# A change to a kernel

A Trainium2 kernel in raw Bass. Each change is traced through the code before it is run; then its result is given, and at the end why.

## The inputs

From the reference program:

~~~python
kernel_name = 'mk_seq_preln_d1_jaxref_r8_18ed53'
~~~

The reference program's inputs, by name, type and shape:

~~~text
L0_attn_x: float32 [4, 512, 128]
L0_attn_W_kqv: float32 [128, 384]
L0_attn_m: float32 [16, 1, 1]
L0_ffn_Wqkv: float32 [6, 128, 3072]
L0_ffn_q_scale: float32 [6, 64]
L0_ffn_k_scale: float32 [6, 64]
L0_ffn_Wo: float32 [6, 1024, 128]
L0_ffn_ln_g: float32 [6, 128]
L0_ffn_ln_b: float32 [6, 128]
L0_ffn_W1: float32 [6, 128, 682]
L0_ffn_b1: float32 [6, 682]
L0_ffn_W2: float32 [6, 341, 128]
L0_ffn_b2: float32 [6, 128]
~~~

## The kernel

This version passes the check below. Parts that the changes do not touch are left out, as marked.

~~~python
from contextlib import ExitStack
import numpy as np
import concourse.bass as bass
from concourse import mybir
F32 = mybir.dt.float32
F32R = mybir.dt.float32r
BF16 = mybir.dt.bfloat16
ALU = mybir.AluOpType
ACT = mybir.ActivationFunctionType
AX_X = mybir.AxisListType.X
P = 128
SEQS, TOK, D = 4, 512, 128
CHUNKS = TOK // P
HEADS = 16
GLOBAL_DIM = D // HEADS
GROUP = 4
SLOT = P // GROUP
MAX_ROW = 3 * GLOBAL_DIM + 4
GROUPS = SEQS * GROUP
STEPS = 2 * CHUNKS
DEPTH = 6
DIM_HEAD = 64
INNER = HEADS * DIM_HEAD
PAIRS = INNER // P
WINDOW = 32
QK_SCALE = 8.0
HALF_P = P // 2
REACH = HALF_P + WINDOW
NEAR = CHUNKS * REACH
TILES = 2 * CHUNKS
GPB = HEADS // GROUP
HALF_HEAD = DIM_HEAD // 2
FFN = int(D * 4 * 2 / 3)
FFN_TILES = [(j * P, min(P, FFN - j * P)) for j in range(-(-FFN // P))]
NF = len(FFN_TILES)
BODIES = DEPTH * SEQS
LN_EPS = 1e-5
MASKED = -1e30
NORM_SHIFT = 20
NORM_CAP = 1e12
LN_EXP = "natural_log_exp_and_others"
V_HALF = CHUNKS
Q_PARTS = 3
V_W = 2
EXTRA = {(2, 0): 79, (2, 1): 1, (3, 0): 1, (3, 1): 1, (4, 0): 1, (4, 1): 1, (5, 0): 1, (5, 1): 1, (6, 0): 1, (6, 1): 1, (7, 0): 1, (7, 1): 1, (8, 0): 1, (8, 1): 1, (9, 0): 1, (9, 1): 1, (10, 0): 1, (10, 1): 1, (11, 0): 1, (11, 1): 1, (12, 0): 1, (12, 1): 1, (13, 0): 1, (13, 1): 1, (14, 0): 1, (14, 1): 1, (15, 0): 1, (15, 1): 1}
def rotary_constants():
    half = np.arange(0, DIM_HEAD, 2, dtype=np.float32)
    inv_freq = (1.0 / np.float32(10000.0) ** (half / DIM_HEAD)).astype(np.float32)
    t = np.arange(TOK, dtype=np.float32)
    freqs = t[:, None] * inv_freq[None, :]
    freqs = np.concatenate([freqs, freqs], -1)
    base = ((half + np.float32(0.4 * DIM_HEAD)) / np.float32(1.4 * DIM_HEAD)).astype(np.float32)
    power = ((t - TOK // 2) / np.float32(WINDOW // 2)).astype(np.float32)
    scale = base[None, :] ** power[:, None]
    scale = np.concatenate([scale, scale], -1).astype(np.float32)
    inv = np.float32(1.0) / scale
    tables = [np.cos(freqs) * scale * np.float32(QK_SCALE), np.sin(freqs) * scale * np.float32(QK_SCALE),
              np.cos(freqs) * inv, np.sin(freqs) * inv]
    return np.stack([np.tile(x[:, 0:HALF_HEAD].T, (GROUP, 1)) for x in tables], 1).astype(np.float32)
def shape_constants():
# ... lines 61 to 65 left out
    near = np.tile(np.where(seen, 0.0, MASKED), (1, CHUNKS))
    first = near.copy()
    first[:, 0:WINDOW] = MASKED
    def by_rows(a):
        return np.tile(a.reshape(2, WINDOW, -1).transpose(1, 0, 2).reshape(WINDOW, -1), (GROUP, 1))
    masks = np.concatenate([by_rows(np.eye(HALF_P)), by_rows(first), by_rows(near), np.eye(P)], 1).astype(np.float32)
    strips = [np.tile(a.reshape(GROUP, SLOT, P).transpose(1, 0, 2).reshape(SLOT, -1), (GROUP, 1))
# ... lines 73 to 95 left out
LOW_Q, LOW_K, SIGN_Q, SIGN_K, M_HI_Q, M_LO_Q, M_HI_K, M_LO_K, C_EPS, C_TINY, C_SHIFT, C_ZERO = range(12)
def build_program(nc, x, w_kqv, m, w_qkv, q_scale, k_scale, w_o, ln_g, ln_b, w_1, b_1, w_2, b_2,
                  rotary, masks, blocks, wide, out):
    with ExitStack() as ctx:
        def sb(name, shape, dt=F32):
            return ctx.enter_context(nc.sbuf_tensor(name, shape, dt))
        def sem(name):
            return ctx.enter_context(nc.semaphore(name))
        ring = [ctx.enter_context(nc.psum_tensor(f"ring{i}", [P, 2, 512], F32)) for i in range(4)]
        bank = [ring[i // 2][:, i % 2, :] for i in range(8)]
# ... lines 106 to 117 left out
        eye, mean_w, head_ones = (wide_sb[:, i * P:(i + 1) * P] for i in range(3))
        q_pos = wide_sb[:, 3 * P:3 * P + TOK]
        k_pos = wide_sb[:, 3 * P + TOK:3 * P + 2 * TOK]
        def const(i, rows=P):
            return wide_sb[0:rows, 3 * P + 2 * TOK + i:3 * P + 2 * TOK + i + 1]
# ... lines 123 to 146 left out
        sq_sum = sb("sq_sum", [P, 2, TOK])
        ss_hi = sb("ss_hi", [P, TOK], F32R)
        ss_lo = sb("ss_lo", [P, TOK], F32R)
        ones_r = sb("ones_r", [P, P], F32R)
# ... lines 151 to 231 left out
        a_og = sem("g_group_out")
        a_ot = sem("g_group_turned")
        a_inv = sem("g_sums_inverted")
        a_oe = sem("g_heads_normed")
        a_x1 = sem("g_x_residual")
        a_yt = sem("g_y_turned")
        a_state = sem("g_state_ready")
        s_xin = sem("x_in_loaded")
        s_xs = sem("xs_ready")
        s_xhi = sem("xs_hi_written")
        s_p = [sem("q_proj"), sem("k_proj")]
        s_sq = [sem("q_squared"), sem("k_squared")]
        s_ss = [sem("q_squares_summed_and_parted"), sem("k_squares_summed")]
        s_lt = [sem("q_layer_tables"), sem("k_layer_tables")]
        s_tab = [sem("q_times_tables"), sem("k_times_tables")]
        s_rot = [sem("q_rotated"), sem("k_rotated")]
        s_n2 = [sem("q_norm2"), sem("k_norm2")]
        s_ln = [sem("q_ln"), sem("k_ln")]
        s_r = [sem("q_rnorm"), sem("k_rnorm")]
        s_fin = [sem("q_final"), sem("k_final")]
        s_v = sem("v_proj")
        s_ve = sem("v_out")
        s_s = sem("scores_for_max")
        s_mx = sem("max_ready")
        s_tm = sem("max_turned")
# ... lines 257 to 287 left out
        O_BANK, TURN_BANK = bank[6], bank[7]
        def ring_order():
            order = [(1, 0, i) for i in range(1)]
            for g in range(GROUPS + 1):
                by_query = [(1, g, i) for i in range(STEPS)] if g < GROUPS else []
                by_key = [(2, g - 1, i) for i in range(STEPS)] if g > 0 else []
                rest = by_query[1:2] + [x for i in range(6) for x in by_query[2 + i:3 + i] + by_key[i:i + 1]]
                order += (by_query[0:1] if g > 0 else []) + rest + by_key[6:]
            return order
        RING = ring_order()
        PLACE = {step: at for at, step in enumerate(RING)}
# ... lines 299 to 310 left out
        TURNS = turn_order()
        NORMS = [x for x in TURNS if x[0] in "xy"]
        def ring_pair(phase, g, i):
            return ring[PLACE[phase, g, i] % 3]
        block = ctx.enter_context(nc.Block())
        @block.sync
        def _(sp):
# ... lines 318 to 328 left out
            def load_pair(l, pair):
                sp.dma_start(w_raw[:, pair % 2, :, :],
                             w_qkv[l, :, :].rearrange("d (t n) -> d t n", t=3)[:, :, pair * P:(pair + 1) * P]
                             ).then_inc(s_raw[pair % 2], 16)
            def load_wo(l):
                if not (isinstance(l, int) and l == 0):
                    sp.wait_ge(f_wb, SEQS * l)
                rows = w_o[l, :, :].rearrange("(g h x j) n -> h x j g n", g=GPB, h=GROUP, x=2)
                for h in range(GROUP):
                    for half in range(2):
                        sp.dma_start(wo_sb[h * SLOT:(h + 1) * SLOT, half::2, :], rows[h, half]).then_inc(s_wo, 16)
            def load_w1(l):
                if not (isinstance(l, int) and l == 0):
                    sp.wait_ge(s_w1s, l)
                sp.dma_start(w1_raw[:], w_1[l, :, :]).then_inc(s_w1, 16)
            def load_w2(l):
                if not (isinstance(l, int) and l == 0):
                    sp.wait_ge(f_w2, SEQS * l)
                sp.dma_start(w2_sb[:, 0:NF - 1, :], w_2[l, 0:(NF - 1) * P, :].rearrange("(a p) n -> p a n", p=P)
                             ).then_inc(s_w2, 16)
                sp.dma_start(w2_sb[0:FFN_TILES[-1][1], NF - 1, :], w_2[l, (NF - 1) * P:FFN, :]).then_inc(s_w2, 16)
            def load_input(g, s, ready=None):
                if not (isinstance(g, int) and g == 0):
                    sp.wait_ge(s_xs, g)
                if ready is not None:
                    sp.wait_ge(s_zero, 1)
                    sp.wait_ge(f_x, ready)
                sp.dma_start(x_in[0:HALF_P, :], state[0:HALF_P, s * TOK:(s + 1) * TOK]).then_inc(s_xin, 16)
                sp.dma_start(x_in[HALF_P:P, 1:TOK], state[HALF_P:P, s * TOK:(s + 1) * TOK - 1]).then_inc(s_xin, 16)
            def body(g, s, l_rest=None, l_w2=None, l_next=None, first=False, last=False):
                if l_rest is not None:
                    sp.wait_ge(f_x, g - 1)
                    load_w1(l_rest)
                    load_input(g + 1, s + 1)
                elif not last:
                    load_input(g + 1, (s + 1) % SEQS, 1 if first and s < 2 else g - 1)
                if l_w2 is not None:
                    load_w2(l_w2)
                for p in range(PAIRS):
                    if l_next is not None:
                        if p == 0:
                            sp.wait_ge(s_w, PAIRS * l_next - 1)
                            load_pair(l_next, 0)
                        if p + 1 < PAIRS:
                            sp.wait_ge(s_w, PAIRS * l_next + p)
                            load_pair(l_next, p + 1)
                    if l_rest is not None:
                        if p == 2:
                            load_wo(l_rest)
# ... lines 378 to 397 left out
            load_input(0, 0, 1)
            def layer(l, first=False, last=False):
                body(SEQS * l, 0, l_rest=None if first else l, first=first)
                body(SEQS * l + 1, 1, l_w2=None if first else l, first=first)
                body(SEQS * l + 2, 2, first=first)
                body(SEQS * l + SEQS - 1, SEQS - 1, l_next=None if last else l + 1, first=first, last=last)
# ... lines 404 to 413 left out
        PARAM_LOADS = 1 + 4 * GROUP + 3 + 2 * NF
        CONST_LOADS = 4 + 4
        @block.gpsimd
        def _(pool):
# ... lines 418 to 438 left out
            def sum_squares(n, i):
                pool.wait_ge(s_sq[i], n + 1)
                if not (isinstance(n, int) and n == 0):
                    pool.wait_ge(s_n2[i], n)
                pool.tensor_tensor(sq_sum[:, i, :], sq[:, i, 0, :], sq[:, i, 1, :], ALU.add).then_inc(s_ss[i], 1)
            def rotate(n, i, x):
                pool.wait_ge(s_tab[i], n + 1)
                rot = pool.tensor_tensor(rotated[:, i, x, :], by_cos[:, i, x, :], by_sin[:, i, 1 - x, :], ALU.add)
                if x == 1:
                    rot.then_inc(s_rot[i], 1)
            def rotary(n):
                sum_squares(n, 0)
                rotate(n, 0, 0)
                sum_squares(n, 1)
                rotate(n, 0, 1)
                rotate(n, 1, 0)
                rotate(n, 1, 1)
            HALF = D // 2
            def shift_tokens(f):
                pool.wait_ge(f_mid, f + 1)
                if not (isinstance(f, int) and f == 0):
                    pool.wait_ge(f_cen, f)
                pool.tensor_tensor(scratch[0:HALF, 1:2], zero[0:HALF, :], zero[0:HALF, :], ALU.add)
                at = (f % SEQS) * TOK
                pool.tensor_copy(x_sh[0:HALF, :], state[0:HALF, bass.ds(at, TOK)])
                pool.tensor_copy(x_sh[HALF:P, 1:TOK], state[HALF:P, bass.ds(at, TOK - 1)]).then_inc(f_sh, 1)
                pool.wait_ge(f_sh, f + 1)
            def split_w1(l):
                pool.wait_ge(s_w1, 16 * (l + 1))
                if isinstance(l, int) and l == 0:
                    pool.wait_ge(f_x, 1)
                else:
                    pool.wait_ge(f_h, 2 * NF * SEQS * l)
                pool.tensor_tensor(w1_hi[:], w1_raw[:], zero.to_broadcast([P, 2 * FFN]), ALU.add).then_inc(p_w1, 1)
                pool.wait_ge(p_w1, l + 1)
                pool.tensor_tensor(w1_lo[:], w1_raw[:], w1_hi[:].bitcast(F32), ALU.subtract).then_inc(s_w1s, 1)
            def body(g, age=2, l_next=None, last=False):
                for grp in range(GPB):
                    n = GPB * g + grp
                    if grp == 1 and age > 0:
                        shift_tokens(g - 1)
                    if not (last and grp == GPB - 1):
                        rotary(n + 1)
                        if grp == 0:
                            pool.wait_ge(s_rot[1], n + 2)
                    if l_next is not None:
                        pool.wait_ge(s_p[1], n + 1)
                        pool.wait_ge(s_v, V_HALF * (2 * g + (1 if grp < GPB // 2 else 2)))
                        for pair in (2 * grp, 2 * grp + 1):
                            split_pair(l_next, pair)
                        if grp == 0:
                            pool.wait_ge(s_w, PAIRS * l_next + 2)
            pool.wait_ge(s_const, 16 * CONST_LOADS)
            def split_group(g, k):
                j = 2 * g + k
                pool.wait_ge(a_hi, j + 1)
                pool.tensor_tensor(part_hi[:], part_hi[:], (add_q, add_k)[k][:, g % GROUP, :], ALU.add).then_inc(a_mix, 1)
                pool.wait_ge(a_mix, j + 1)
                pool.tensor_tensor(qa[:, g % GROUP, :] if k == 0 else ka[g % GROUP], part_hi[:], scaled[:], ALU.add
                                   ).then_inc(a_qk, 1)
# ... lines 499 to 503 left out
            rotary(0)
            def layer(l, first=False, last=False):
                body(SEQS * l, age=0 if first else 2)
                body(SEQS * l + 1, age=1 if first else 2)
                split_w1(l)
                body(SEQS * l + 2)
                body(SEQS * l + SEQS - 1, l_next=None if last else l + 1, last=last)
# ... lines 511 to 516 left out
        def _(pe):
            def three(dst, lhs, rhs, stop=True):
                (lh, ll), (rh, rl) = lhs, rhs
                pe.matmul(dst, lh, rh, start=True, stop=False)
                pe.matmul(dst, lh, rl, start=False, stop=False)
                return pe.matmul(dst, ll, rh, start=False, stop=True)
            pe.wait_ge(s_const, 16 * CONST_LOADS)
            def ring_free(phase, g, i):
                at = PLACE[phase, g, i]
                if at >= 3:
                    old_phase, old_g, old_i = RING[at - 3]
                    pe.wait_ge(a_max if old_phase == 1 else a_exp, STEPS * old_g + old_i + 1)
            def turn_bank_free(what, i):
                at = TURNS.index((what, i))
                if at > 0:
                    old, n = TURNS[at - 1]
                    emptied = {"x": a_xte, "qk": a_hi, "v": a_ve, "max": a_qm, "out": a_oe, "y": a_state}[old]
                    pe.wait_ge(emptied, n + 1)
            def turn_x(what, s):
                turn_bank_free(what, s)
                pe.wait_ge(a_xn, NORMS.index((what, s)) + 1)
                for c in range(CHUNKS):
                    mm = pe.transpose(TURN_BANK[:, c * P:(c + 1) * P], x_nrm[:, c, :], eye)
                mm.then_inc(a_xt if what == "x" else a_yt, 1)
            def project_values(s):
                turn_bank_free("v", s)
                for c in range(CHUNKS):
                    mm = pe.matmul(TURN_BANK[:, c * P:(c + 1) * P], xn_t[s % 2][:, c * P:(c + 1) * P],
                                   wkqv_sb[:, 2 * P:3 * P], start=True, stop=True)
                mm.then_inc(a_v, 1)
            def extra(count):
                width = TOK if count == 1 else HALF_P
                for _ in range(count):
                    pe.matmul(TURN_BANK[:, 0:width], eye16, mask_sb[:, 0:width], start=True, stop=True)
            def project_group(g, k):
                s, grp = divmod(g, GROUP)
                turn_bank_free("qk", 2 * g + k)
                extra(EXTRA.get((g, k), 0))
                if grp == 0 and k == 0:
                    pe.wait_ge(a_xte, s + 1)
                if g == 0:
                    pe.wait_ge(a_m, 1)
                pe.matmul(TURN_BANK[:], (wq_pad, wk_pad)[k][:, grp * P:(grp + 1) * P], xn_t[s % 2][:],
                          start=True, stop=True).then_inc(a_proj, 1)
            def scores_by_query(g, i):
                c, pair = divmod(i, 2)
# ... lines 563 to 577 left out
            def turn_max_rows(g):
                turn_bank_free("max", g)
                pe.wait_ge(a_max, STEPS * (g + 1))
                for c in range(CHUNKS):
                    mm = pe.transpose(TURN_BANK[:, c * P:(c + 1) * P], row_max[:, g % 2, c, :], eye)
                mm.then_inc(a_tn, 1)
# ... lines 584 to 615 left out
            def turn_group(g):
                turn_bank_free("out", g)
                pe.wait_ge(a_og, g + 1)
                for c in range(CHUNKS):
                    mm = pe.transpose(TURN_BANK[:, c * P:(c + 1) * P], o_group[:, c * P:(c + 1) * P], eye)
                mm.then_inc(a_ot, 1)
# ... lines 622 to 666 left out
            def head_rows(r):
                return slice(SLOT * r, SLOT * (r + 1))
            def half(e):
                return slice(HALF_P * e, HALF_P * (e + 1))
# ... lines 671 to 691 left out
            def max_banks_free(n, g, grp, age):
                if not (isinstance(n, int) and n == 0):
                    pe.wait_ge(s_lns, n)
                if grp == 1:
                    if age > 0:
                        pe.wait_ge(f_mid, g)
                    if age > 1:
                        pe.wait_ge(f_gelu, NF * g - NF - 1)
                if grp == 2 and age > 1:
                    pe.wait_ge(f_he, NF * g - NF - 1)
            def keys_banks_free(n, g, grp, age, nxt):
                if grp == 0:
                    pe.wait_ge(s_ve, V_HALF * (2 * g + 1) + 1)
                if grp == 1:
                    pe.wait_ge(s_ve, V_HALF * (2 * g + 1) + 3)
                if grp == 2 and age > 1:
                    pe.wait_ge(f_he, NF * g - NF)
                if grp == 3 and nxt:
                    pe.wait_ge(s_ve, V_HALF * (2 * g + 2) + 2)
            def project(n, g, grp, i, parts=(0, 1)):
                if i == 0:
                    pe.wait_ge(s_w, PAIRS * (g // SEQS) + 2 * grp + 2)
                    if grp == 0:
                        pe.wait_ge(s_xs, g + 1)
                for x in parts:
                    mm = three(ring[2 + i][:, x, :], (wqk_hi[:, i, grp, x, :], wqk_lo[:, i, grp, x, :]), (xs_hi, xs_lo))
                if 1 in parts:
                    mm.then_inc(s_p[i], 1)
            def norm2_q(n):
                pe.wait_ge(s_tab[0], n + 1)
                pe.wait_ge(s_ss[0], Q_PARTS * n + 3)
                pe.matmul(bank[4], ones_r[:], ss_hi[:], start=True, stop=False)
                pe.matmul(bank[4], ones_r[:], ss_lo[:], start=False, stop=True).then_inc(s_n2[0], 1)
            def norm2_k(n):
                pe.wait_ge(s_tab[1], n + 1)
                pe.wait_ge(s_ss[1], n + 1)
                pe.matmul(bank[6], head_ones, sq_sum[:, 1, :], start=True, stop=True).then_inc(s_n2[1], 1)
            def value_tile(g, half_, c, b):
                if c == 0:
                    pe.wait_ge(s_w, PAIRS * (g // SEQS) + PAIRS // 2 * (half_ + 1))
                at = slice(half_ * INNER // 2, (half_ + 1) * INNER // 2)
                lhs = (xs_hi[:, c * P:(c + 1) * P], xs_lo[:, c * P:(c + 1) * P])
                three(bank[b], lhs, (wv_hi[:, at], wv_lo[:, at])).then_inc(s_v, 1)
            def upper_half(ap):
                return ap.bitcast(BF16)[:, 1::2]
            def max_scores(n):
                pe.wait_ge(s_fin[0], n + 1)
                pe.wait_ge(s_fin[1], n + 1)
                for b in range(2):
                    for e in range(2):
                        for r in range(GROUP):
                            pe.matmul(max_bank[r][half(e), 0:NEAR], eye_half[head_rows(r), b, :],
                                      (near_first, near_mask)[e][head_rows(r), b, :], start=(b == 0), stop=False)
                for c in range(CHUNKS):
                    for x in range(2):
                        for e in range(2):
                            for r in range(GROUP):
                                at = HALF_P * (2 * c + e)
                                mm = pe.matmul(max_bank[r][half(e), c * REACH:(c + 1) * REACH],
                                               upper_half(q_fin[head_rows(r), x, at:at + HALF_P]),
                                               upper_half(k_fin[head_rows(r), x, at:at + REACH]), start=False,
                                               stop=(c == CHUNKS - 1 and x == 1))
                mm.then_inc(s_s, 1)
            def turn_max(n):
                pe.wait_ge(s_mx, 2 * n + 2)
                for c in range(CHUNKS):
                    mm = pe.matmul(bank[7][:, c * P:(c + 1) * P], neg_max[:, c, :], eye16, start=True, stop=True)
                mm.then_inc(s_tm, 1)
# ... lines 760 to 774 left out
            def take_maxima(n):
                pe.wait_ge(s_nm, n + 1)
                for e in range(2):
                    for r in range(GROUP):
                        row = slice(SLOT * r, SLOT * r + 1)
                        seen = neg_row[row, HALF_P * e:HALF_P * e + TOK].rearrange("p (c q) -> p c q", c=CHUNKS)
                        mm = pe.matmul(bank[r][half(e), 0:NEAR].rearrange("p (c q) -> p c q", c=CHUNKS),
                                       ones16[row, :], seen[:, :, 0:REACH], start=False, stop=True)
                mm.then_inc(s_st, 1)
            def attend_part(grp, x, e, dst, fresh):
                for i in range(CHUNKS):
                    tile = 2 * i + e
                    at = HALF_P * tile
                    q = min(REACH, TOK - at)
                    for r in range(GROUP):
                        head = GROUP * grp + r
                        first = head * DIM_HEAD + x * HALF_HEAD
                        w = ones32[half(e), :] if x == 2 else v_sb[half(e), i, first:first + HALF_HEAD]
                        yield (dst[head_rows(r), at:at + q], w, probs_t[half(e), r, i * REACH:i * REACH + q],
                               fresh and i == 0)
            def attend(n, g, grp, phase):
                if phase == 0:
                    pe.wait_ge(s_const, 16 * CONST_LOADS)
                    pe.wait_ge(s_e, 2 * n + 2)
                    if grp == 0:
                        pe.wait_ge(s_ve, V_HALF * (2 * g + 1))
                    if grp == 2:
                        pe.wait_ge(s_ve, V_HALF * (2 * g + 2))
                else:
                    pe.wait_ge(s_const, 16 * CONST_LOADS)
                    pe.wait_ge((s_half, s_sums)[phase - 1], n + 1)
                even, odd = ((2, 0), (1, 2), (0, 1))[phase]
                fresh = ((True, True), (True, False), (False, False))[phase]
                steps = list(zip(attend_part(grp, even, 0, bank[even], fresh[0]), attend_part(grp, odd, 1, bank[odd], fresh[1])))
                for at in range(0, len(steps), GROUP):
                    for side in range(2):
                        for step in steps[at:at + GROUP]:
                            dst, w, p, start = step[side]
                            mm = pe.matmul(dst, w, p, start=start, stop=True, skip_group_check=True)
                mm.then_inc((s_half, s_sums, s_o)[phase], 1)
            def out_proj(f, half_, part):
                l = f // SEQS
                if half_ == 0 and part == 0:
                    pe.wait_ge(s_wo, 16 * 2 * GROUP * (l + 1))
                for a in (GPB * half_ + 2 * part, GPB * half_ + 2 * part + 1):
                    mm = pe.matmul(bank[(5, 7)[half_]], wo_sb[:, a, :], o_feat[:, a, :], start=(a % GPB == 0), stop=(a % GPB == GPB - 1))
                if part == 1:
                    mm.then_inc((f_wa, f_wb)[half_], 1)
            def mean(f):
                pe.wait_ge(f_sh, f + 1)
                pe.matmul(bank[5], mean_w, x_sh[:], start=True, stop=True).then_inc(f_mean, 1)
            def var(f):
                pe.wait_ge(f_sq, f + 1)
                pe.matmul(bank[5], mean_w, sq_f[:], start=True, stop=True).then_inc(f_var, 1)
            def up(f, i):
                l = f // SEQS
                at, n = FFN_TILES[i % NF]
                off = at + (FFN if i < NF else 0)
                if i == 0:
                    pe.wait_ge(f_ylo, f + 1)
                    pe.wait_ge(s_w1s, l + 1)
                three(bank[(5, 3, 4, 7, 3, 6)[i]][0:n, :], (w1_hi[:, off:off + n], w1_lo[:, off:off + n]), (y_hi, y_lo)
                      ).then_inc(f_h, 1)
            def down(f, tiles):
                l = f // SEQS
                if tiles[0] == 0:
                    pe.wait_ge(f_he, NF * (f + 1))
                    pe.wait_ge(s_w2, 32 * (l + 1))
                for j in tiles:
                    n = FFN_TILES[j][1]
                    mm = pe.matmul(bank[5], w2_sb[0:n, j, :], gates[0:n, j, :], start=(j == 0), stop=(j == NF - 1))
                if tiles[-1] == NF - 1:
                    mm.then_inc(f_w2, 1)
            def body(g, age=2, last=False):
                f, old = g - 1, g - 2
                for grp in range(GPB):
# ... lines 851 to 870 left out
                    turned_scores(n, (0, 1))
                    if nxt:
                        keys_banks_free(n, g, grp, age, nxt)
                        project(n + 1, gn, grp_n, 1, parts=(0,))
                        pe.wait_ge(s_nm, n + 1)
                        project(n + 1, gn, grp_n, 1, parts=(1,))
                    turned_scores(n, (2, 3))
                    take_maxima(n)
                    if nxt:
                        pe.wait_ge(s_tab[0], n + 2)
                    if grp == 0 and age > 1:
                        up(old, 0)
                    if grp == 1 and age > 0:
                        mean(f)
                    if grp == 2 and age > 0:
                        var(f)
                    if grp == 3 and nxt:
                        value_tile(g + 1, 0, 2, 5)
                    if nxt:
                        norm2_q(n + 1)
                    attend(n, g, grp, 0)
                    if grp == 0 and age > 1:
                        up(old, 1)
                    if nxt:
                        norm2_k(n + 1)
                    if grp == 0 and age > 0:
                        out_proj(f, 1, 0)
                    if grp == 1 and age > 1:
                        up(old, 3)
                    attend(n, g, grp, 1)
                    if grp == 0:
                        if age > 1:
                            pe.wait_ge(s_ln[0], n + 2)
                            up(old, 2)
                        if age > 0:
                            out_proj(f, 1, 1)
                    if grp == 1 and age > 1:
                        up(old, 4)
                    if grp == 2 and age > 1:
                        pe.wait_ge(f_ln, g)
                        down(old, range(NF))
                    if grp == 3 and nxt:
                        pe.wait_ge(s_ln[0], n + 2)
                        value_tile(g + 1, 0, 3, 4)
# ... lines 915 to 936 left out
            norm2_k(0)
            pe.wait_ge(s_tab[0], 1)
            pe.wait_ge(s_ln[0], 1)
            for c, b in enumerate((5, 4, 0, 1)):
# ... lines 941 to 983 left out
        def _(act):
            def rstd_of(what, s):
                n = NORMS.index((what, s))
                act.wait_ge(a_mv, n + 1)
                act.activation(rstd, mean_var[:, :, 1], ACT.Ln, bias=const(C_EPS)).then_inc(a_ln, 1)
                act.wait_ge(a_ln, n + 1)
                act.activation(rstd, rstd, ACT.Exp, scale=-0.5).then_inc(a_rstd, 1)
            def turned_x_out(s):
                act.wait_ge(a_xt, s + 1)
                act.activation(xn_t[s % 2][:], TURN_BANK[:], ACT.Copy).then_inc(a_xte, 1)
            def state_out(s):
                act.wait_ge(a_yt, s + 1)
                act.activation(state[:, s * TOK:(s + 1) * TOK], TURN_BANK[:], ACT.Copy).then_inc(a_state, 1)
            def values_out(s):
                act.wait_ge(a_v, s + 1)
                for c in range(CHUNKS):
                    one = act.activation(v_slots[s % 2][c].rearrange("p (h r) -> p h r", r=SLOT)[:, :, 0:GLOBAL_DIM],
                                         TURN_BANK[:, c * P:(c + 1) * P].rearrange("p (h d) -> p h d", d=GLOBAL_DIM),
                                         ACT.Copy)
                one.then_inc(a_ve, 1)
            def scale_group(g, k):
                j = 2 * g + k
                act.wait_ge(a_proj, j + 1)
                if j > 0:
                    act.wait_ge(a_qk, j)
                act.activation(scaled[:], TURN_BANK[:], ACT.Identity, scale=const((LOW_Q, LOW_K)[k]))
                act.activation(part_hi[:].bitcast(F32R), TURN_BANK[:], ACT.Identity, scale=const((SIGN_Q, SIGN_K)[k])
                               ).then_inc(a_hi, 1)
            def exps_global(g, i):
                c, pair = divmod(i, 2)
                n = TOK - c * P
                act.wait_ge(a_s2, STEPS * g + i + 1)
                if CHUNKS * g + c >= 3:
                    act.wait_ge(a_o, CHUNKS * g + c - 2)
                act.activation(pt_glob[(CHUNKS * g + c) % 3][:, 2 * pair:2 * pair + 2, 0:n],
                               ring_pair(2, g, i)[:, :, 0:n], ACT.Exp).then_inc(a_exp, 1)
            def group_out(g):
                act.wait_ge(a_o, CHUNKS * (g + 1))
                if g > 0:
                    act.wait_ge(a_ot, g)
                act.activation(o_group[:], O_BANK[:], ACT.Copy).then_inc(a_og, 1)
            act.preload_act_table_set(LN_EXP)
            act.wait_ge(s_const, 16 * CONST_LOADS)
# ... lines 1027 to 1057 left out
                    rstd_of("y", s - 1)
            state_out(SEQS - 1)
            def layer_tables(l, i):
                if not (isinstance(l, int) and l == 0):
                    act.wait_ge(s_tab[i], GPB * SEQS * l)
                for part, x, factor in ((0, 0, 0), (0, 1, 1), (1, 0, 0), (1, 1, 2)):
                    one = act.activation(tabs[:, i, part, x, :], rot_sb[:, 2 * i + part, :], ACT.Identity,
                                         scale=scales[:, i, factor, bass.ds(l, 1)])
                one.then_inc(s_lt[i], 1)
            def square(n, i):
                act.wait_ge(s_p[i], n + 1)
                if not (isinstance(n, int) and n == 0):
                    act.wait_ge(s_ss[i], Q_PARTS * n if i == 0 else n)
                act.activation(sq[:, i, :, :], ring[2 + i][:], ACT.Square).then_inc(s_sq[i], 1)
            def upper_part(n):
                act.wait_ge(s_ss[0], Q_PARTS * n + 1)
                act.activation(ss_hi[:], sq_sum[:, 0, :], ACT.Copy).then_inc(s_ss[0], 1)
            def rnorm(n, i):
                act.wait_ge(s_n2[i], n + 1)
                if not (isinstance(n, int) and n == 0):
                    act.wait_ge(s_fin[i], n)
                act.activation(r_norm[:, i, :], bank[4 + 2 * i], ACT.Ln, bias=const(C_TINY),
                               scale=float(2 ** NORM_SHIFT)).then_inc(s_ln[i], 1)
                act.wait_ge(s_ln[i], n + 1)
                act.activation(r_norm[:, i, :], r_norm[:, i, :], ACT.Exp, bias=const(C_SHIFT), scale=-0.5
                               ).then_inc(s_r[i], 1)
            def value_out(g, half_, c, b):
                if c == 0 and half_ == 1 and not (isinstance(g, int) and g == 0):
                    act.wait_ge(s_o, GPB * g)
                if c == 0 and half_ == 0 and not (isinstance(g, int) and g == 0):
                    act.wait_ge(s_o, GPB * g - GPB // 2)
                act.wait_ge(s_v, V_HALF * (2 * g + half_) + c + 1)
                act.activation(v_sb[:, c, half_ * INNER // 2:(half_ + 1) * INNER // 2], bank[b], ACT.Copy
                               ).then_inc(s_ve, 1)
            def max_row(n):
                act.wait_ge(s_tm, n + 1)
                if not (isinstance(n, int) and n == 0):
                    act.wait_ge(s_st, n)
                act.activation(neg_row[:, 0:TOK], bank[7], ACT.Copy).then_inc(s_nm, 1)
            def exps(n):
                act.wait_ge(s_st, n + 1)
                if not (isinstance(n, int) and n == 0):
                    act.wait_ge(s_o, n)
                for pair in range(2):
                    act.activation(probs_t[:, 2 * pair:2 * pair + 2, :], ring[pair][:, :, 0:NEAR], ACT.Exp
                                   ).then_inc(s_e, 1)
            def invert_sums(n):
                act.wait_ge(s_sums, n + 1)
                if not (isinstance(n, int) and n == 0):
                    act.wait_ge(s_nrm, n)
                act.activation(inv_sums[:], bank[2], ACT.Ln).then_inc(s_lns, 1)
                act.wait_ge(s_lns, n + 1)
                act.activation(inv_sums[:], inv_sums[:], ACT.Exp, scale=-1.0).then_inc(s_sum, 1)
            def square_f(f):
                act.wait_ge(f_cen, f + 1)
                act.activation(sq_f[:], x_cen[:], ACT.Square).then_inc(f_sq, 1)
            def rstd_ffn(f):
                act.wait_ge(f_var, f + 1)
                act.activation(rstd_f, bank[5], ACT.Ln, bias=const(C_EPS)).then_inc(f_ln, 1)
                act.wait_ge(f_ln, f + 1)
                act.activation(rstd_f, rstd_f, ACT.Exp, scale=-0.5).then_inc(f_rstd, 1)
            def gelus(f):
                l = f // SEQS
                act.preload_act_table(ACT.Gelu)
                for i, b in ((0, 5), (1, 3), (2, 4)):
                    n = FFN_TILES[i][1]
                    act.wait_ge(f_h, 2 * NF * f + i + 1)
                    act.activation(gates[0:n, i, :], bank[b][0:n, :], ACT.Gelu, bias=b1_sb[0:n, i, bass.ds(l, 1)]
                                   ).then_inc(f_gelu, 1)
            def body(g, age=2, l_next=None, last=False):
                f, old = g - 1, g - 2
                for grp in range(GPB):
                    n = GPB * g + grp
                    nxt = not (last and grp == GPB - 1)
                    if nxt:
                        square(n + 1, 0)
                    if grp == 0:
                        value_out(g, 1, 0, 6)
                    if grp == 1:
                        value_out(g, 1, 2, 6)
                    if grp == 3 and nxt:
                        value_out(g + 1, 0, 1, 6)
                    max_row(n)
                    if nxt:
                        upper_part(n + 1)
                        square(n + 1, 1)
                    exps(n)
                    if nxt:
                        rnorm(n + 1, 0)
                    if grp == 2 and age > 0:
                        rstd_ffn(f)
                    if grp == 3 and nxt:
                        value_out(g + 1, 0, 2, 5)
                    if nxt:
                        rnorm(n + 1, 1)
                    invert_sums(n)
                    if grp == 0 and age > 1:
                        gelus(old)
                    if grp == 0:
                        value_out(g, 1, 1, 5)
                        if age > 1:
                            act.preload_act_table_set(LN_EXP)
                    if grp == 1 and age > 0:
                        square_f(f)
                    if grp == 1:
                        value_out(g, 1, 3, 4)
                    if grp == 2 and l_next is not None:
                        layer_tables(l_next, 0)
                    if grp == 2 and not last:
                        value_out(g + 1, 0, 0, 4)
                    if grp == 2 and l_next is not None:
                        layer_tables(l_next, 1)
                    if grp == 3 and nxt:
                        value_out(g + 1, 0, 3, 4)
            act.wait_ge(v0, 23)
            for i in range(2):
                layer_tables(0, i)
            for i in range(2):
                square(0, i)
            upper_part(0)
            for i in range(2):
                rnorm(0, i)
            for c, b in enumerate((5, 4, 0, 1)):
                value_out(0, 0, c, b)
            def layer(l, first=False, last=False):
                body(SEQS * l, age=0 if first else 2)
                body(SEQS * l + 1, age=1 if first else 2)
                body(SEQS * l + 2)
                body(SEQS * l + SEQS - 1, l_next=None if last else l + 1, last=last)
            layer(0, first=True)
            with act.Fori(1, DEPTH - 1) as l:
                layer(l)
            layer(DEPTH - 1, last=True)
            gelus(BODIES - 2)
            act.preload_act_table_set(LN_EXP)
# ... lines 1193 to 1196 left out
        def _(dve):
# ... lines 1198 to 1214 left out
            dve.wait_ge(v0, 12)
            dve.tensor_tensor(m_lo, m_col[:], m_round[:].bitcast(F32), ALU.subtract).then_inc(v0, 1)
            dve.wait_ge(v0, 13)
            for slots in v_slots[0] + v_slots[1]:
# ... lines 1219 to 1250 left out
            def normalise(what, s):
                n = NORMS.index((what, s))
                if n > 0:
                    old, old_s = NORMS[n - 1]
                    dve.wait_ge(a_xt if old == "x" else a_yt, old_s + 1)
                dve.wait_ge(a_rstd, n + 1)
                for c in range(CHUNKS):
                    one = dve.tensor_scalar(x_nrm[:, c, :], x_tok[:, s * CHUNKS + c, :],
                                            mean_var[:, c, 0:1], rstd[:, c:c + 1], ALU.subtract, ALU.mult)
                one.then_inc(a_xn, 1)
            def query_max(g, i):
                c, pair = divmod(i, 2)
                dve.wait_ge(a_s1, STEPS * g + i + 1)
                at = 2 * pair * SLOT + MAX_ROW
                dve.tensor_reduce(row_max[:, g % 2, c, at:at + SLOT + 1:SLOT], ring_pair(1, g, i)[:, :, 0:(c + 1) * P],
                                  AX_X, ALU.max, negate=True).then_inc(a_max, 1)
            def max_into_rows(g):
                dve.wait_ge(a_tn, g + 1)
                dve.tensor_tensor(qa[:, g % GROUP, :], TURN_BANK[:], qa[:, g % GROUP, :].bitcast(F32), ALU.add
                                  ).then_inc(a_qm, 1)
# ... lines 1271 to 1281 left out
            def add_residual(s):
                dve.wait_ge(a_oe, GROUP * (s + 1))
                xs_ = x_tok[:, s * CHUNKS:(s + 1) * CHUNKS, :]
                dve.tensor_tensor(xs_, xs_, o_glob, ALU.add).then_inc(a_x1, 1)
# ... lines 1286 to 1316 left out
            HALF = D // 2
# ... lines 1318 to 1321 left out
            dve.tensor_scalar(scales[:, :, 2, :], scales[:, :, 1, :], -1.0, None, ALU.mult).then_inc(v0, 1)
            dve.wait_ge(v0, 23)
            dve.memset(scratch[:, 0:1], 0.0).then_inc(f_x, 1)
            def times_tables(n, l, i):
                dve.wait_ge(s_sq[i], n + 1)
                if l is not None:
                    dve.wait_ge(s_lt[i], l + 1)
                if not (isinstance(n, int) and n == 0):
                    dve.wait_ge(s_rot[i], n)
                    dve.wait_ge(s_fin[i], n)
                dve.tensor_tensor(by_cos[:, i, :, :], ring[2 + i][:], tabs[:, i, 0, :, :], ALU.mult)
                dve.tensor_tensor(by_sin[:, i, :, :], ring[2 + i][:], tabs[:, i, 1, :, :], ALU.mult).then_inc(s_tab[i], 1)
            def lower_part(n):
                dve.wait_ge(s_ss[0], Q_PARTS * n + 2)
                dve.tensor_tensor(ss_lo[:], sq_sum[:, 0, :], ss_hi[:].bitcast(F32), ALU.subtract).then_inc(s_ss[0], 1)
            def final(n, i):
                dve.wait_ge(s_r[i], n + 1)
                dve.wait_ge(s_rot[i], n + 1)
                if not (isinstance(n, int) and n == 0):
                    dve.wait_ge(s_st, n)
                dst = (q_fin[:, :, 0:TOK], k_fin[:, :, WINDOW:])[i]
                dve.scalar_tensor_tensor(out=dst, in0=r_norm[:, i, :].unsqueeze(1).to_broadcast([P, 2, TOK]),
                                         scalar=NORM_CAP, in1=rotated[:, i, :, :],
                                         op0=ALU.min, op1=ALU.mult).then_inc(s_fin[i], 1)
            def maxima(n):
                if not (isinstance(n, int) and n == 0):
                    dve.wait_ge(s_tm, n)
                dve.wait_ge(s_s, n + 1)
                for pair in range(2):
                    at = 2 * pair * SLOT
                    dve.tensor_reduce(neg_max[:, :, at:at + SLOT + 1:SLOT].rearrange("p c h -> p h c"),
                                      max_ring[pair][:, :, 0:NEAR].rearrange("p h (c k) -> p h c k", c=CHUNKS),
                                      AX_X, ALU.max, negate=True).then_inc(s_mx, 1)
            def shifted_input(g):
                dve.wait_ge(s_xin, 32 * (g + 1))
                dve.tensor_copy(xs_hi, x_in[:]).then_inc(s_xhi, 1)
                dve.wait_ge(s_xhi, g + 1)
                dve.tensor_tensor(xs_lo, x_in[:], xs_hi.bitcast(F32), ALU.subtract).then_inc(s_xs, 1)
            def normalise_out(n, grp):
                dve.wait_ge(s_sum, n + 1)
                dve.wait_ge(s_o, n + 1)
                dve.tensor_tensor(o_feat[:, 2 * grp:2 * grp + 2, :], ring[0][:],
                                  inv_sums[:].unsqueeze(1).to_broadcast([P, 2, TOK]), ALU.mult).then_inc(s_nrm, 1)
            def first_half(g):
                at = (g % SEQS) * TOK
                dve.wait_ge(f_wa, g + 1)
                dve.tensor_tensor(state[:, bass.ds(at, TOK)], bank[5], state[:, bass.ds(at, TOK)], ALU.add
                                  ).then_inc(f_part, 1)
            def mid(f):
                at = (f % SEQS) * TOK
                dve.wait_ge(f_wb, f + 1)
                dve.wait_ge(f_part, f + 1)
                dve.tensor_tensor(state[:, bass.ds(at, TOK)], bank[7], state[:, bass.ds(at, TOK)], ALU.add
                                  ).then_inc(f_mid, 1)
            def centre(f):
                dve.wait_ge(f_mean, f + 1)
                dve.tensor_tensor(x_cen[:], x_sh[:], bank[5], ALU.subtract).then_inc(f_cen, 1)
            def norm_ffn(f):
                l = f // SEQS
# ... lines 1381 to 1387 left out
                dve.scalar_tensor_tensor(out=y_lo, in0=y_f[:], scalar=shift, in1=y_hi.bitcast(F32),
                                         op0=ALU.add, op1=ALU.subtract).then_inc(f_ylo, 1)
            def value(f, j):
                l = f // SEQS
                n = FFN_TILES[j][1]
                dve.wait_ge(f_h, 2 * NF * f + NF + j + 1)
                dve.wait_ge(f_gelu, NF * (f + 1))
                dve.scalar_tensor_tensor(out=gates[0:n, j, :], in0=bank[(7, 3, 6)[j]][0:n, :],
                                         scalar=b1_sb[0:n, NF + j, bass.ds(l, 1)], in1=gates[0:n, j, :],
                                         op0=ALU.add, op1=ALU.mult).then_inc(f_he, 1)
            def residual(f):
                l = f // SEQS
                at = (f % SEQS) * TOK
                dve.wait_ge(f_w2, f + 1)
                dve.wait_ge(f_mid, f + 1)
                dve.scalar_tensor_tensor(out=state[:, bass.ds(at, TOK)], in0=bank[5],
                                         scalar=vecs[:, 2, bass.ds(l, 1)], in1=state[:, bass.ds(at, TOK)],
                                         op0=ALU.add, op1=ALU.add).then_inc(f_x, 1)
            def body(g, age=2, last=False):
                f, old = g - 1, g - 2
                for grp in range(GPB):
                    n = GPB * g + grp
                    nxt = not (last and grp == GPB - 1)
                    l = None if grp + 1 < GPB else (g + 1) // SEQS
                    maxima(n)
                    if grp == 2 and age > 1:
                        value(old, 2)
                    if nxt:
                        times_tables(n + 1, l, 0)
                        lower_part(n + 1)
                        times_tables(n + 1, l, 1)
                    if grp == 2 and not last:
                        dve.wait_ge(s_p[1], GPB * (g + 1))
                        dve.wait_ge(s_v, V_HALF * (2 * g + 2))
                        shifted_input(g + 1)
                    if grp == 1 and age > 0:
                        centre(f)
                    if nxt:
                        final(n + 1, 0)
                    if grp == 1 and age > 1:
                        value(old, 0)
                    if grp == 3 and age > 0:
                        norm_ffn(f)
                    if nxt:
                        final(n + 1, 1)
                    if grp == 0 and age > 0:
                        mid(f)
                    if grp == 1 and age > 1:
                        value(old, 1)
                    if grp == 2 and age > 1:
                        residual(old)
                    normalise_out(n, grp)
                    if grp == 3:
                        first_half(g)
            shifted_input(0)
            times_tables(0, 0, 0)
            lower_part(0)
            times_tables(0, 0, 1)
            for i in range(2):
                final(0, i)
            body(0, age=0)
            body(1, age=1)
            with dve.Fori(2, BODIES - 1) as g:
                body(g)
            body(BODIES - 1, last=True)
            f = BODIES - 1
            mid(f)
            centre(f)
            for j in range(NF):
                value(f - 1, j)
            residual(f - 1)
# ... lines 1459 to 1462 left out
            for i in range(SEQS * CHUNKS):
                dve.wait_ge(o_t, i // 4 + 1)
                dve.tensor_tensor(x_tok[:, i, :], x_tok[:, i, :], bank[(i // 4) % 2][:, (i % 4) * P:(i % 4 + 1) * P],
                                  ALU.add).then_inc(o_e, 1)
_INS = ['L0_attn_x', 'L0_attn_W_kqv', 'L0_attn_m', 'L0_ffn_Wqkv', 'L0_ffn_q_scale', 'L0_ffn_k_scale', 'L0_ffn_Wo',
        'L0_ffn_ln_g', 'L0_ffn_ln_b', 'L0_ffn_W1', 'L0_ffn_b1', 'L0_ffn_W2', 'L0_ffn_b2']
def kernel(**inputs):
# ... lines 1470 to 1476 left out
    for name, a in host:
        arrays[f"in_{name}"] = a
        args.append(nc.dram_tensor(f"in_{name}", a.shape, mybir.dt.from_np(a.dtype), kind="ExternalInput").ap())
    out = nc.dram_tensor("out_0", (SEQS, TOK, D), F32, kind="ExternalOutput").ap()
# ... lines 1481 to 1484 left out
~~~

## The check

Each version is built for the chip and then run in the instruction-level simulator with its race detector on. The run must end, and the outputs must be finite and agree with the reference within bounds. A version can fail by a data race, a semaphore race, a deadlock, NaN or inf, wrong values, a read of memory that it has not written, or a refusal by the build. The simulator fills memory that was never written with NaN and refuses most reads of bytes that still belong to an earlier tile. The race detector takes semaphore waits and drains, with what follows from them, as order. Queue order serves between TensorE's matmuls and transposes, except in the row-tile case below; on another engine it does not order a compute instruction's write after an earlier compute instruction's read, whatever the distance. It also counts as data races, when nothing orders them, two engines on one PSUM bank and 32-partition quadrant, reads included; two matmuls from different row tiles of one tiling mode into one bank and quadrant; and two Pool instructions in which different Q7 cores both read or both write the same 16 partitions, the cores being counted from each operand's start partition. A wait on an engine's compute instruction covers its earlier compute instructions. Most reads of SBUF or PSUM bytes last written under another tensor's name are refused, padding included.

## Change 1, to the kernel above

~~~diff
--- before.py
+++ after.py
@@ -40,9 +40,9 @@
 NORM_CAP = 1e12
 LN_EXP = "natural_log_exp_and_others"
 V_HALF = CHUNKS
-Q_PARTS = 3
+PARTS = 3
 V_W = 2
-EXTRA = {(2, 0): 79, (2, 1): 1, (3, 0): 1, (3, 1): 1, (4, 0): 1, (4, 1): 1, (5, 0): 1, (5, 1): 1, (6, 0): 1, (6, 1): 1, (7, 0): 1, (7, 1): 1, (8, 0): 1, (8, 1): 1, (9, 0): 1, (9, 1): 1, (10, 0): 1, (10, 1): 1, (11, 0): 1, (11, 1): 1, (12, 0): 1, (12, 1): 1, (13, 0): 1, (13, 1): 1, (14, 0): 1, (14, 1): 1, (15, 0): 1, (15, 1): 1}
+EXTRA = {(2, 0): 77, (2, 1): 1, (3, 0): 1, (3, 1): 1, (4, 0): 1, (4, 1): 1, (5, 0): 1, (5, 1): 1, (6, 0): 1, (6, 1): 1, (7, 0): 1, (7, 1): 1, (8, 0): 1, (8, 1): 1, (9, 0): 1, (9, 1): 1, (10, 0): 1, (10, 1): 1, (11, 0): 1, (11, 1): 1, (12, 0): 1, (12, 1): 1, (13, 0): 1, (13, 1): 1, (14, 0): 1, (14, 1): 1, (15, 0): 1, (15, 1): 1}
 def rotary_constants():
     half = np.arange(0, DIM_HEAD, 2, dtype=np.float32)
     inv_freq = (1.0 / np.float32(10000.0) ** (half / DIM_HEAD)).astype(np.float32)
@@ -241,7 +241,7 @@
         s_xhi = sem("xs_hi_written")
         s_p = [sem("q_proj"), sem("k_proj")]
         s_sq = [sem("q_squared"), sem("k_squared")]
-        s_ss = [sem("q_squares_summed_and_parted"), sem("k_squares_summed")]
+        s_ss = [sem("q_squares_summed_and_parted"), sem("k_squares_summed_and_parted")]
         s_lt = [sem("q_layer_tables"), sem("k_layer_tables")]
         s_tab = [sem("q_times_tables"), sem("k_times_tables")]
         s_rot = [sem("q_rotated"), sem("k_rotated")]
@@ -719,13 +719,14 @@
                     mm.then_inc(s_p[i], 1)
             def norm2_q(n):
                 pe.wait_ge(s_tab[0], n + 1)
-                pe.wait_ge(s_ss[0], Q_PARTS * n + 3)
+                pe.wait_ge(s_ss[0], PARTS * n + 3)
                 pe.matmul(bank[4], ones_r[:], ss_hi[:], start=True, stop=False)
                 pe.matmul(bank[4], ones_r[:], ss_lo[:], start=False, stop=True).then_inc(s_n2[0], 1)
             def norm2_k(n):
                 pe.wait_ge(s_tab[1], n + 1)
-                pe.wait_ge(s_ss[1], n + 1)
-                pe.matmul(bank[6], head_ones, sq_sum[:, 1, :], start=True, stop=True).then_inc(s_n2[1], 1)
+                pe.wait_ge(s_ss[1], PARTS * n + 3)
+                pe.matmul(bank[6], ones_r[:], ss_hi[:], start=True, stop=False)
+                pe.matmul(bank[6], ones_r[:], ss_lo[:], start=False, stop=True).then_inc(s_n2[1], 1)
             def value_tile(g, half_, c, b):
                 if c == 0:
                     pe.wait_ge(s_w, PAIRS * (g // SEQS) + PAIRS // 2 * (half_ + 1))
@@ -891,13 +892,17 @@
                     attend(n, g, grp, 0)
                     if grp == 0 and age > 1:
                         up(old, 1)
-                    if nxt:
+                    if grp == 0 and nxt:
                         norm2_k(n + 1)
                     if grp == 0 and age > 0:
                         out_proj(f, 1, 0)
                     if grp == 1 and age > 1:
                         up(old, 3)
+                    if grp == 1 and nxt:
+                        norm2_k(n + 1)
                     attend(n, g, grp, 1)
+                    if grp > 1 and nxt:
+                        norm2_k(n + 1)
                     if grp == 0:
                         if age > 1:
                             pe.wait_ge(s_ln[0], n + 2)
@@ -1067,11 +1072,15 @@
             def square(n, i):
                 act.wait_ge(s_p[i], n + 1)
                 if not (isinstance(n, int) and n == 0):
-                    act.wait_ge(s_ss[i], Q_PARTS * n if i == 0 else n)
+                    act.wait_ge(s_ss[i], PARTS * n)
                 act.activation(sq[:, i, :, :], ring[2 + i][:], ACT.Square).then_inc(s_sq[i], 1)
-            def upper_part(n):
-                act.wait_ge(s_ss[0], Q_PARTS * n + 1)
-                act.activation(ss_hi[:], sq_sum[:, 0, :], ACT.Copy).then_inc(s_ss[0], 1)
+            def upper_part(n, i):
+                act.wait_ge(s_ss[i], PARTS * n + 1)
+                if i == 1:
+                    act.wait_ge(s_n2[0], n + 1)
+                elif not (isinstance(n, int) and n == 0):
+                    act.wait_ge(s_n2[1], n)
+                act.activation(ss_hi[:], sq_sum[:, i, :], ACT.Copy).then_inc(s_ss[i], 1)
             def rnorm(n, i):
                 act.wait_ge(s_n2[i], n + 1)
                 if not (isinstance(n, int) and n == 0):
@@ -1139,10 +1148,11 @@
                         value_out(g + 1, 0, 1, 6)
                     max_row(n)
                     if nxt:
-                        upper_part(n + 1)
+                        upper_part(n + 1, 0)
                         square(n + 1, 1)
                     exps(n)
                     if nxt:
+                        upper_part(n + 1, 1)
                         rnorm(n + 1, 0)
                     if grp == 2 and age > 0:
                         rstd_ffn(f)
@@ -1174,7 +1184,8 @@
                 layer_tables(0, i)
             for i in range(2):
                 square(0, i)
-            upper_part(0)
+            for i in range(2):
+                upper_part(0, i)
             for i in range(2):
                 rnorm(0, i)
             for c, b in enumerate((5, 4, 0, 1)):
@@ -1331,9 +1342,9 @@
                     dve.wait_ge(s_fin[i], n)
                 dve.tensor_tensor(by_cos[:, i, :, :], ring[2 + i][:], tabs[:, i, 0, :, :], ALU.mult)
                 dve.tensor_tensor(by_sin[:, i, :, :], ring[2 + i][:], tabs[:, i, 1, :, :], ALU.mult).then_inc(s_tab[i], 1)
-            def lower_part(n):
-                dve.wait_ge(s_ss[0], Q_PARTS * n + 2)
-                dve.tensor_tensor(ss_lo[:], sq_sum[:, 0, :], ss_hi[:].bitcast(F32), ALU.subtract).then_inc(s_ss[0], 1)
+            def lower_part(n, i):
+                dve.wait_ge(s_ss[i], PARTS * n + 2)
+                dve.tensor_tensor(ss_lo[:], sq_sum[:, i, :], ss_hi[:].bitcast(F32), ALU.subtract).then_inc(s_ss[i], 1)
             def final(n, i):
                 dve.wait_ge(s_r[i], n + 1)
                 dve.wait_ge(s_rot[i], n + 1)
@@ -1414,8 +1425,9 @@
                         value(old, 2)
                     if nxt:
                         times_tables(n + 1, l, 0)
-                        lower_part(n + 1)
+                        lower_part(n + 1, 0)
                         times_tables(n + 1, l, 1)
+                        lower_part(n + 1, 1)
                     if grp == 2 and not last:
                         dve.wait_ge(s_p[1], GPB * (g + 1))
                         dve.wait_ge(s_v, V_HALF * (2 * g + 2))
@@ -1441,8 +1453,9 @@
                         first_half(g)
             shifted_input(0)
             times_tables(0, 0, 0)
-            lower_part(0)
+            lower_part(0, 0)
             times_tables(0, 0, 1)
+            lower_part(0, 1)
             for i in range(2):
                 final(0, i)
             body(0, age=0)
~~~

### Trace

1. Hunks, in order.
   - `Q_PARTS` becomes `PARTS` (3). `EXTRA[(2, 0)]` goes from 79 to 77.
   - `s_ss[1]` is renamed.
   - `norm2_q` waits with `PARTS`. `norm2_k` waits `s_ss[1] >= PARTS * n + 3` and does two matmuls of `ones_r` with `ss_hi`, `ss_lo` into bank 6.
   - PE body: `norm2_k(n + 1)` keeps its place for grp 0, moves behind `up(old, 3)` for grp 1, and behind `attend(n, g, grp, 1)` for grp 2 and 3.
   - ACT: `square` waits `PARTS * n` for both i. `upper_part(n, i)` gains waits on `s_n2`. A second call stands after `exps(n)`, and one in the prologue.
   - DVE: `lower_part(n, i)`, with a second call after `times_tables(n + 1, l, 1)`, and one in the prologue.

2. EXTRA. `extra(77)` writes `TURN_BANK[:, 0:64]` after `turn_bank_free`, and `project_group` overwrites the bank with `start=True`. Two fewer fillers remove no wait. Closed.

3. Counts of `s_ss[1]`. For n = 0: Pool makes 1, ACT waits 1 and makes 2, DVE waits 2 and makes 3, PE waits 3. For n = 1: Pool's `sum_squares(1, 1)` waits `s_n2[1] >= 1`, which follows PE's wait for 3, then makes 4; ACT makes 5, DVE 6. For n = 95 they are 286, 287, 288. Can two increments meet one wait? Each increment follows a wait on the one before, so no. `square(n, 1)` waits 3n, DVE's increment of the previous group.

4. Shared `ss_hi`. `upper_part(n, 1)` overwrites what `norm2_q(n)` and `lower_part(n, 0)` read. Its line `act.wait_ge(s_n2[0], n + 1)` covers PE, and PE had waited `s_ss[0] >= 3n + 3`, which covers DVE. `upper_part(n, 0)` waits `s_n2[1] >= n`, and the same holds for k. At n = 0 no earlier user exists.

5. Shared `ss_lo`. `lower_part(n, 1)` waits `s_ss[1] >= 3n + 2`, raised by an ACT instruction issued after its wait for `s_n2[0] >= n + 1`. The order reaches DVE. `lower_part(n, 0)` is symmetric.

6. `sq_sum[:, 1, :]` now has ACT and DVE as readers. Pool rewrites it after `s_n2[1] >= n`, that is after `norm2_k(n - 1)`, which had waited for both parts. Closed.

7. Operands. `ss_hi`, `ss_lo`, `ones_r` are F32R in SBUF, and the q path already feeds them to PE. The output is 512 fp32 columns, one bank. The line that fills `ones_r` is left out; q has the same head layout, and `norm2_q` already uses it to sum over head rows.

8. Deadlock, middle trip. ACT: `exps(n)`, then `upper_part(n + 1, 1)`, which needs Pool's sum (`square(n + 1, 1)` is earlier on ACT) and `norm2_q(n + 1)`. PE reaches `norm2_q` after `take_maxima(n)`, needing `s_tab[0]` and `lower_part(n + 1, 0)`, both earlier on DVE than the new call. PE then takes `attend` phase 0 with `s_e` from `exps(n)`. DVE's `lower_part(n + 1, 1)` needs only ACT's part. `rnorm(n + 1, 1)` precedes `invert_sums(n)`; for grp 2 and 3 `norm2_k` comes after phase 1, which needs only `s_half`. No cycle. Prologue: `upper_part(0, 1)` needs `norm2_q(0)`; its call is in omitted lines, before or after `norm2_k(0)` not shown.

9. The moved `norm2_k` carries a wait: `pe.wait_ge(s_tab[1], n + 1)`. Called with n + 1 it waits `s_tab[1] >= n + 2`, the end of DVE's `times_tables(n + 1, l, 1)`, which reads all of `ring[3]`, banks 6 and 7. Which PE writes to bank 6 or 7 relied on it?
   - grp 0: `out_proj(f, 1, 0)` writes bank 7. `norm2_k` still stands before it. Closed.
   - grp 2 and 3: between the old and new place stands only `attend` phase 1, on banks 1 and 2. Closed for the printed part.
   - grp 1: `up(old, 3)` uses `bank[(5, 3, 4, 7, 3, 6)[3]]`, bank 7, with 128 partitions. It used to follow `norm2_k`; now it precedes it.

10. Does another wait order `up(old, 3)` behind `times_tables(n + 1, l, 1)`? Take g = 2, grp 1, n = 9, age 2. PE projects k of group 10 into banks 6 and 7 (`project(n + 1, gn, grp_n, 1, parts=(1,))` writes bank 7). Then its printed waits are:
   - `s_nm >= 10` (in `take_maxima`): ACT's `max_row(9)`, unrelated to the k tables.
   - `s_tab[0] >= 11`: DVE's q tables, issued before the k tables.
   - `f_sh >= 2` in `mean(1)`: Pool's `shift_tokens`, issued before `rotary(10)`.
   - `s_ss[0] >= 33`: `lower_part(10, 0)`, issued on DVE before `times_tables(10, l, 1)`.
   - `s_e >= 20` in `attend` phase 0: `exps(9)`, issued on ACT after `square(10, 1)`. This covers ACT's read of bank 7, not DVE's.
   - `up(old, 3)` itself has waits only for i == 0.
   The omitted `turned_scores` runs before the q-table wait; DVE gets to the k tables only after `lower_part(10, 0)`, which needs ACT's `upper_part(10, 0)`. Even supposing a wait there covered some earlier DVE work, PE's printed path asks nothing of `s_tab[1] >= 11` before bank 7 is written. No printed line gives it.

11. Effect of step 10. The first matmul of `three` has `start=True` on bank 7. DVE reads `ring[3][:]` twice, for `by_cos` and `by_sin`. DVE may be late there: it waits for `s_sq[1]`, `s_rot[1] >= 10` and `s_fin[1] >= 10`. The Trainium skill's PSUM page has a TensorE write beside a VectorE read of one bank and quadrant as a collision, and also the data would be overwritten. Nothing holds the two apart, so the detector need not see an actual overlap.

12. Remaining places. Bank 6 after `norm2_k`: `rnorm` reads it, and the next k projection follows `max_scores(n + 1)`, which waits `s_fin[1]`, after `s_r[1]`. The place of `up(old, 5)` on bank 6 is left out. `up(old, 4)` on bank 3 is past phase 1 as before.

13. Weighing. The hi/lo handshakes hold and no cycle shows in the printed body. The unordered pair is `up(old, 3)` writing bank 7 against DVE's `times_tables(n + 1, l, 1)` reading it, first at g = 2, grp 1. It needs no omitted line to arise, so a data race is forecast.

Verdict before the run: it fails with a data race (chance of passing: 7 in 100).

### Result

The version failed with a data race.

~~~text
PsumBankConflict: PSUM bank conflict (core 0): PE WRITE(ring3) and the earlier DVE READ(ring3) both use PSUM bank 7, partitions 0-31, and nothing orders them: the earlier instruction is DVE instruction #456 and engine PE is only synchronized with DVE instructions through #454.
Prior Instruction I-14558 : DVE TensorTensor out=[dt.float32@by_sin_set+1024:[[2048, 128], [1, 1024]]] in=[dt.float32@ring3_set:[[1024, 128], [1, 1024]], dt.float32@tabs_set+3072:[[4096, 128], [1, 1024]]] op=AluOpType.mult  update:S[k_times_tables]++1
Current Instruction I-8461 :  PE Matmult out=[dt.float32@ring3_set+512:[[1024, 128], [1, 512]]] in=[dt.float32r@parts_sb_set+1024:[[2048, 128], [1, 512]], dt.float32r@w1_hi_set:[[682, 128], [1, 128]]] start_tensor_calc=True stop_tensor_calc=False tile_size=(128, 128) tile_position=(0, 0) 
~~~

## Trying a fix

Steps 9 to 11 found it: PE's write with w1_hi to ring3, bank 7, is up(old, 3). DVE #456 is the by_sin read that raises k_times_tables. PE's order through #454 stops before both k-table reads. The repair must supply s_tab[1] >= n + 2 before that write, with norm2_k left in its new place.

~~~diff
--- before.py
+++ after.py
@@ -898,4 +898,5 @@
                         out_proj(f, 1, 0)
                     if grp == 1 and age > 1:
+                        pe.wait_ge(s_tab[1], n + 2)
                         up(old, 3)
                     if grp == 1 and nxt:
~~~

DVE raises s_tab[1] to n + 2 on its by_sin read for group n + 1, and a wait on it covers the by_cos read too. Those reads need the q handshake and earlier groups' results, nothing that PE issues after the wait, so no cycle appears. No count changes. What remains is omitted code: the prologue order of norm2_q(0) and norm2_k(0), and any bank 6 write that leaned on the old place. Chance of passing: 86 in 100.

The patched version passed the check.

The pass bears out the added wait: it covers both k-table reads in every grp 1 trip with `age > 1`, and it asks for that order alone. Those reads also need `s_sq[1]` for their own group, which rests on the k projection; PE issues that before the wait, so the try's conclusion that no cycle appears stands. The patch cures the fault in the simulator; it was not run on a chip. It gives up the overlap of `up(old, 3)` with those reads, which the first kernel did not have either. The wait could also be had by calling `norm2_k(n + 1)` before `up(old, 3)` in grp 1, at the cost of that part of the move.

## Why change 1 failed

The deciding rule is the check's: two engines on one PSUM bank and quadrant must be ordered. Before the change, the `s_tab[1]` wait inside `norm2_k(n + 1)` protected the bank 7 write, because the call stood before `up(old, 3)`.

The fault can show on a chip too. The Trainium skill's PSUM page has a TensorE write and a VectorE read of one bank and quadrant at the same time raise `PSUM_COLLISION`, and the colliding read can return wrong data.

The trace in hindsight. The forecast was right. Steps 9 and 10 decided it and hold: the moved `s_tab[1]` wait, then the list of PE's remaining waits, in which `s_ss[0] >= 33` is the newest on DVE. The `s_const` wait in `attend` was left off that list and orders nothing here. Step 8's statement that phase 1 needs only `s_half` leaves out the same wait, which adds no cycle.

Step 7 rested on the left-out fill of `ones_r`, step 8 on an unseen prologue order, step 12 on the unseen place of `up(old, 5)`. The patched version's pass settles these doubts for the simulator. The message does not print g or grp, so g = 2, grp 1 is likely.

To carry over. When a call that holds a semaphore wait is moved later on a TensorE queue, list each instruction it used to precede, and check that another wait still orders that instruction behind the other engines' accesses it relied on, both reads and writes of its PSUM bank and quadrant included.
